# A change to a kernel

A Trainium2 kernel in raw Bass. Each change is traced through the code before it is run; then its result is given, and at the end why.

## The inputs

The reference program's inputs, by name, type and shape:

~~~text
x: float32 [32, 128, 128]
ctx_1024: float32 [32, 77, 128]
g_xattn: float32 [1]
g_ffn: float32 [1]
L0_xattn_w_q: float32 [128, 128]
L0_xattn_w_k: float32 [128, 128]
L0_xattn_w_v: float32 [128, 128]
L0_xattn_w_o: float32 [128, 128]
L0_ffn_sW1: float32 [1, 128, 512]
L0_ffn_sb1: float32 [1, 512]
L0_ffn_sW2: float32 [1, 512, 128]
L0_ffn_sb2: float32 [1, 128]
L0_ffn_rW1: float32 [15, 128, 256]
L0_ffn_rb1: float32 [15, 256]
L0_ffn_rW2: float32 [15, 256, 128]
L0_ffn_rb2: float32 [15, 128]
L0_ffn_gW: float32 [128, 15]
L0_ffn_gb: float32 [15]
~~~

## The kernel

This version passes the check below. Parts that the changes do not touch are left out, as marked.

~~~python
import math
from contextlib import ExitStack
import concourse.bass as bass
from concourse import mybir
P = 128
F32 = mybir.dt.float32
F32R = mybir.dt.float32r
I32 = mybir.dt.int32
U32 = mybir.dt.uint32
ALU = mybir.AluOpType
ACT = mybir.ActivationFunctionType
AX = mybir.AxisListType
EPS = 1e-5
def flamingo_kernel(nc, x, ctxT, g_xattn, g_ffn, wqT, wkT, wvT, woT, w1_chunks, b1_cols, sW2, packs, b2, sb2,
                    gW, gb, ident, picks, consts, out):
    B, S, D = x.shape
    KP = ctxT.shape[1] // B
    KV = KP - 1
    H, DK = 16, 8
    HQ = 4
    HG = H // HQ
    GR = HQ * DK
    KS = 3 * GR
    KT = KS + HQ
    QIN, KIN = 4 * 16, 3 * HQ * 16
    GB = 4
    NG = B // GB
    GT = GB * S
    GK = GB * KP
    EP = gW.shape[1]
    E = EP - 1
    NCH = w1_chunks.shape[1]
    CR, CS = 2, 4
    K = 3
    SCALE = float(DK) ** -0.5
    HALF = NG // 2
    BT = HALF * GT
    BLK = 256
    BC = BLK // P
    NB = BT * K // BLK + E - 1
    NU = 2 * NB
    NW = -(-NB // 3)
    NX = NY = 4
    AREA = 4096
    SPARE = (E - 1) * AREA + BT + 2 * BLK
    HALF_ROWS = (E + 1) * AREA
    WPK = packs.shape[2]
    VP = 64
    ROUTE = 13
    PIECES = -(-NCH // 4)
    TABLE_AT = HALF * GB + 9
    xd = nc.dram_tensor("rows_by_expert", [2 * HALF_ROWS, D], F32)
    qd = nc.dram_tensor("q_split", [2, P, 2, GT], F32)
    kd = nc.dram_tensor("k_split", [2, P, 2, GK], F32)
    yd = [nc.dram_tensor(f"outs_by_block{h}", [NB * BLK, D], F32) for h in range(2)]
    with ExitStack() as ctx:
        def sb(name, shape, dt=F32):
            return ctx.enter_context(nc.sbuf_tensor(name, shape, dt))
        def sem(name):
            return ctx.enter_context(nc.semaphore(name))
        x_all = sb("x_all", [P, B, D])
        xn2_all = sb("xn2_all", [P, B, D])
# ... lines 63 to 72 left out
        after = con[:, 0:P]
# ... lines 74 to 77 left out
        before = con[:, at + 3 * E:at + 4 * E]
# ... lines 79 to 86 left out
        ident_r = sb("ident_r", [P, P], F32R)
        half_pow = sb("half_pow", [P, GB])
        euler = sb("euler", [P, 1])
        gelu_probe = sb("gelu_probe", [P, 2])
        gates = sb("gates", [P, 2])
        tanh_g = sb("tanh_g", [P, 2])
        zeros = sb("zeros", [P, 4 * D])
        stats1 = sb("stats1", [P, GB, 6])
        stats2 = sb("stats2", [P, 2 * GB, 6])
        mv1, mv2 = (sb(n, [P, GB, 2]) for n in ("mv1", "mv2"))
        var1, rstd1, shift1, var2, rstd2, shift2 = (sb(n, [P, GB]) for n in ("var1", "rstd1", "shift1", "var2", "rstd2", "shift2"))
        zero_rows = sb("zero_rows", [P, P], F32R)
        xn = sb("xn", [P, GB, D])
        xnT = sb("xnT", [P, GT])
        q_parts = sb("q_parts", [P, 2, GT], F32R)
        k_parts = sb("k_parts", [P, 2, GK], F32R)
        q_stack = sb("q_stack", [P, 2, HG, GT], F32R)
        k_heads = sb("k_heads", [P, 2, HG, HQ, GB, KP], F32R)
        w1_ring = sb("w1_ring", [P, NX, 2, CR, P], F32R)
        max_cols = sb("max_cols", [P, 2, H], F32R)
        v_pad = sb("v_pad", [P, 2, GB * H // 2 * VP])
# ... lines 108 to 133 left out
        block_words = sb("block_words", [1, 2 * NW], I32)
        block_expert = sb("block_expert", [1, 2 * 3 * NW], I32)
        pad_row = sb("pad_row", [1, 2 * E], I32)
        moved = sb("moved", [P, 2, E])
        where = sb("where", [P, GB * HALF // 2, K, E])
        move = sb("move", [P, GB * HALF // 2, K])
        back_row = sb("back_row", [P, NG, GB * K], I32)
        k_flat = k_heads[:].rearrange("p u g h b k -> p (u g h b k)")
        s_hi, s_lo = ([k_flat[:, 2 * m * GT + r * GT:2 * m * GT + (r + 1) * GT] for r in range(2)] for m in range(2))
        picks_raw = xn2_all[KS:KT, 0:10, :].rearrange("p t d -> p (t d)")[:, 0:HQ * GK]
        picks_r = w1_ring[KS:KT].rearrange("p r m c f -> p (r m c f)")[:, 0:HQ * GK]
        w1_now = [w1_ring[:, r] for r in range(NX)]
        q_flat = q_parts[:].rearrange("p m t -> p (m t)")
        xs_hi, xs_lo = ([q_flat[:, (2 * m + r) * BLK:(2 * m + r + 1) * BLK] for r in range(2)] for m in range(2))
        raw_flat = w_raw[:].rearrange("p r c f -> p (r c f)")
        x_rows = [raw_flat[:, r * BLK:(r + 1) * BLK].rearrange("p (c d) -> p c d", c=BC) for r in range(NX)]
        pack_now = [xn[:].rearrange("p b d -> p (b d)")[:, 0:WPK], xnT[:, 0:WPK], k_parts[:].bitcast(F32).rearrange("p m k -> p (m k)")[:, 0:WPK],
                    ctx_buf[:].rearrange("p u k -> p (u k)")[:, 0:WPK]]
        p_flat = probs[:].rearrange("p r t -> p (r t)")
        b2_all = p_flat[:, 0:E * D]
# ... lines 154 to 158 left out
        GBACK = GB * K * D
        back_k = k_flat[:, 4 * GT:4 * GT + 5 * GBACK].bitcast(F32)
        back_q = q_stack[:].bitcast(F32).rearrange("p u g t -> p (u g t)")
        back = [b.rearrange("p (m d) -> p m d", m=GB * K) for b in [v_flat[:, r * GBACK:(r + 1) * GBACK] for r in range(2)]
                + [back_k[:, r * GBACK:(r + 1) * GBACK] for r in range(5)] + [back_q[:, 0:GBACK]]]
        mixed = v_flat[:, 2 * GBACK:2 * GBACK + GT].rearrange("p (b d) -> p b d", b=GB)
        psum = ctx.enter_context(nc.psum_tensor("psum", [P, 8, 512], F32))
        s_ps = [psum[:, 0, :], psum[:, 1, :]]
        st_ps = [psum[:, 2, :], psum[:, 3, :]]
        m_ps = psum[0:HQ, 4, :]
        a_ps = psum[:, 6, :]
        t_ps = psum[:, 7, 0:2 * S]
        onT_ps = psum[:, 7, 2 * S:3 * S]
        y_ps = psum[:, 7, 3 * S:4 * S]
        t_heads = t_ps.rearrange("q (s c) -> q s c", c=32)
        w_in = sem("w_in")
        k_weight_in = sem("k_weight_in")
        gate_in = sem("gate_in")
        b2_in = sem("b2_in")
# ... lines 178 to 191 left out
        q0_in = [sem(f"q0_{b}_in") for b in range(GB)]
        q00_in = [sem(f"q00_{hg}_in") for hg in range(HG)]
        q_zeroed = sem("q_zeroed")
        k0_rest_in = sem("k0_rest_in")
        q_sent = sem("q_sent")
        k_sent = sem("k_sent")
        pads_ready = sem("pads_ready")
        zeroed = sem("zeroed")
        v_zeroed = sem("v_zeroed")
        picks_raw_in = sem("picks_raw_in")
        picks_round = sem("picks_round")
        picks_in = [sem(f"picks{u}_in") for u in range(2)]
        k_zeroed = sem("k_zeroed")
        probs_zeroed = [sem(f"probs{u}_zeroed") for u in range(2)]
        id_ready = sem("id_ready")
        tanh_done = sem("tanh_done")
        small_split = sem("small_split")
        sb2_scaled = sem("sb2_scaled")
        ln1_step = sem("ln1_step")
        ln1_rstd = sem("ln1_rstd")
# ... lines 212 to 225 left out
        mT_done = sem("mT_done")
        m_ready = sem("m_ready")
# ... lines 228 to 285 left out
        MOE_IN = 6 * 16
        def front_bank(g, j):
            return psum[:, (5, 6, 7, 4)[j] if g == 0 else (0, 6, 7, 5)[j] if g == 1 else 5, :]
        def rank_ps(r):
            return psum[:, 6 if r < NG - 2 else 5, 256:256 + GB * EP]
        def logit_ps(r):
            return psum[:, 6 if r < NG - 2 else 5, 320:320 + GB * EP]
        table_ps = psum[:, 5, 384:512]
        def k_loaded(g):
            return (g // 2 + 1) * KIN - (HQ * 16 if g % 2 == 0 else 0)
        def q_loaded(g):
            return (g // 2 + g % 2) * QIN - 16 * (g % 2)
        @block.sync
        def _(sp):
            def load_x(g):
                sp.dma_start(x_all[:, g * GB:(g + 1) * GB, :], x[g * GB:(g + 1) * GB, :, :].rearrange("b t d -> t b d")).then_inc(x_in[g], 16)
            def load_ctx(g):
                if g >= 2:
                    sp.wait_ge(v_done, g - 1)
                sp.dma_start(ctx_buf[:, g % 2, :], ctxT[:, g * GK:(g + 1) * GK]).then_inc(ctx_in[g % 2], 16)
            def send_k(g):
                sp.wait_ge(k_lo_ready, g + 1)
                if g >= 2:
                    sp.wait_ge(k_in[g % 2], k_loaded(g - 2))
                if g == 2:
                    sp.wait_ge(k0_rest_in, HQ * 16)
                sp.dma_start(kd[g % 2], k_parts[:].bitcast(F32)).then_inc(k_sent, 16)
            def load_k(g, first, end):
                if g >= 2:
                    sp.wait_ge(st_done, (g - 1) * GB * HG)
                sp.wait_ge(k_sent, (g + 1) * 16)
                for n in range(first, end):
                    r, hh = divmod(n, HQ)
                    sp.dma_start(k_heads[r * GR + hh * DK:r * GR + (hh + 1) * DK, g % 2, :, hh].bitcast(F32).rearrange("p g b k -> p g (b k)"),
                                 kd[g % 2].rearrange("(g h p) m c -> m h p g c", g=HG, h=HQ)[r // 2, hh]).then_inc(k_in[g % 2], 16)
            def send_q(g):
                sp.wait_ge(q_lo_ready, g + 1)
                if g == 2:
                    for b in range(1, GB):
                        sp.wait_ge(q0_in[b], 3 * 16)
                elif g >= 3:
                    sp.wait_ge(q_in[g % 2], q_loaded(g - 2))
                sp.dma_start(qd[g % 2], q_parts[:].bitcast(F32)).then_inc(q_sent, 16)
            def zero_q(g, done):
                sp.dma_start(q_stack[KS:KT, g % 2].bitcast(F32).rearrange("p g (b s) -> p (g b) s", b=GB), zero_rows[KS:KT, :].bitcast(F32).unsqueeze(1).broadcast_to([HQ, HG * GB, S])
                             ).then_inc(done, 16)
            def direct_q(hg):
                for r, m in enumerate((0, 1, 0)):
                    sp.dma_start(q_stack[r * GR:(r + 1) * GR, 0, hg, 0:S].bitcast(F32), q_parts[hg * GR:(hg + 1) * GR, m, 0:S].bitcast(F32)).then_inc(q00_in[hg], 16)
            def first_q(b):
                sp.wait_ge(q_sent, 16)
                for r, m in enumerate((0, 1, 0)):
                    sp.dma_start(q_stack[r * GR:(r + 1) * GR, 0, :, b * S:(b + 1) * S].bitcast(F32), qd[0].rearrange("(g p) m t -> m p g t", g=HG)[m, :, :, b * S:(b + 1) * S]
                                 ).then_inc(q0_in[b], 16)
            def load_q(g):
                if g >= 2:
                    sp.wait_ge(st_done, (g - 1) * GB * HG)
                if g >= 2:
                    zero_q(g, q_in[g % 2])
                sp.wait_ge(q_sent, (g + 1) * 16)
                for r, m in enumerate((0, 1, 0)):
                    sp.dma_start(q_stack[r * GR:(r + 1) * GR, g % 2].bitcast(F32), qd[g % 2].rearrange("(g p) m t -> m p g t", g=HG)[m]
                                 ).then_inc(q_in[g % 2], 16)
            def load_w1(p):
                ends = min(p * 4 + 4, NCH)
                sp.dma_start(w_raw[:, p % 2, 0:ends - p * 4, :], w1_chunks[:, p * 4:ends, :]).then_inc(w_raw_in[p % 2], 16)
            def pad_rows(h, e):
                row = sp.value_load(pad_row[0:1, h * E + e:h * E + e + 1], min_val=0, max_val=2 * HALF_ROWS - BLK)
                sp.dma_start(xd[bass.ds(row, BLK), :].rearrange("(p c) d -> p (c d)", c=BC), zeros[:, 0:BC * D]).then_inc(pads_in[h], 16)
            codes = {}
            def load_rows(u):
# ... lines 357 to 373 left out
            def load_pack(u):
                if u == 0:
                    sp.wait_ge(xT_done, NG)
                    sp.wait_ge(q_done, NG)
                    sp.wait_ge(v_done, NG)
                    sp.wait_ge(k_sent, NG * 16)
                if u >= NX:
                    sp.wait_ge(l2_done, u - NX + 1)
                sp.dma_start(pack_now[u % NX], packs[bass.ds(codes[u] // (AREA // BLK), 1), :, :].rearrange("e p f -> p (e f)")).then_inc(pack_in[u % NX], 16)
            load_x(0)
            load_ctx(0)
            sp.dma_start(picks_raw, picks).then_inc(picks_raw_in, 16)
            for dst, src in ((w_kT, wkT), (ident_sb, ident)):
                sp.dma_start(dst[:], src).then_inc(k_weight_in, 16)
            load_x(1)
            sp.dma_start(w_qT[:], wqT).then_inc(w_in, 16)
            load_ctx(1)
            for dst, src in ((w_vT, wvT), (w_oT, woT)):
                sp.dma_start(dst[:], src).then_inc(w_in, 16)
            sp.dma_start(gates[:, 0:1], g_xattn.rearrange("(a b) -> a b", a=1).partition_broadcast(P)).then_inc(gate_in, 16)
            sp.dma_start(gates[:, 1:2], g_ffn.rearrange("(a b) -> a b", a=1).partition_broadcast(P)).then_inc(gate_in, 16)
            def load_picks(u):
                sp.wait_ge(picks_round, 1)
                sp.dma_start(k_heads[KS:KT, u].bitcast(F32).rearrange("p g h b k -> p g (h b k)"), picks_r.bitcast(F32).unsqueeze(1).broadcast_to([HQ, HG, HQ * GK])
                             ).then_inc(picks_in[u], 16)
            send_k(0)
            sp.wait_ge(k_zeroed, 1)
            load_picks(0)
            load_k(0, 0, 6)
            sp.wait_ge(q_lo_ready, 1)
            for hg in range(2, HG):
                direct_q(hg)
            send_k(1)
            load_x(2)
            first_q(1)
# ... lines 409 to 449 left out
            def store_rows(u):
                half, v = divmod(u, NB)
                sp.wait_ge(y_ready, u + 1)
                sp.dma_start(yd[half][v * BLK:(v + 1) * BLK, :].rearrange("(p c) d -> p c d", c=BC), y_rows[u % NY]).then_inc(rows_out[u % NY], 16)
# ... lines 454 to 472 left out
            sp.wait_ge(out_done, (NG - 1 + GB) * 16)
        @block.gpsimd
        def _(pool):
            pool.memset(half_pow[:], -0.5)
            pool.memset(euler[:], math.e)
            pool.memset(zeros[:], 0.0).then_inc(zeroed, 1)
            pool.memset(chosen[:].bitcast(F32), 0.0)
            pool.memset(seen[:].bitcast(F32), 0.0)
            pool.memset(ones_r[:].bitcast(F32), 1.0).then_inc(zeroed, 1)
            pool.wait_ge(zeroed, 2)
            nc.gpsimd.tensor_copy(zero_rows[:], zeros[:, 0:P]).then_inc(zeroed, 1)
            def pow1(g):
                pool.wait_ge(ln1_step, 3 * g + 3)
                if g >= 1:
                    pool.wait_ge(xn_ready, g * GB)
                nc.gpsimd.tensor_tensor(rstd1[:], var1[:], half_pow[:], ALU.pow).then_inc(ln1_rstd, 1)
            def pow2(r):
                pool.wait_ge(ln2_step, 2 * r + 2)
                if r >= 1:
                    pool.wait_ge(xn2_ready, r * GB)
                nc.gpsimd.tensor_tensor(rstd2[:], var2[:], half_pow[:], ALU.pow).then_inc(ln2_rstd, 1)
            def scatter(r, first, end):
                half = r // HALF
                if first == 0:
                    pool.wait_ge(rows_placed, r + 1)
                for m in range(first, end):
                    nc.gpsimd.indirect_dma_start(xd[:, :], bass.IndirectOffsetOnAxis(ap=row_of[:, r, m:m + 1], axis=0),
                                                 xn2_all[:, r * GB + m // K, :], None).then_inc(scattered[half], 16)
            def trail_w1(p):
                chunks = slice(p * 4, min(p * 4 + 4, NCH))
                pool.wait_ge(w1_lead, p + 1)
                nc.gpsimd.tensor_tensor(w1[:, 1, chunks, :], w_raw[:, p % 2, 0:chunks.stop - p * 4, :], w1[:, 0, chunks, :].bitcast(F32),
                                        ALU.subtract).then_inc(w1_ready, 1)
                if p + 2 < PIECES:
                    ends = min(p * 4 + 12, NCH)
                    pool.wait_ge(w1_ready, p + 1)
                    nc.gpsimd.dma_start(w_raw[:, p % 2, 0:ends - p * 4 - 8, :], w1_chunks[:, p * 4 + 8:ends, :]).then_inc(w_raw_next[p % 2], 16)
            pool.memset(k_heads[:, 0, 0:2].bitcast(F32), 0.0)
            pow1(0)
            pool.memset(k_heads[:, 0, 2:HG].bitcast(F32), 0.0).then_inc(k_zeroed, 1)
            pool.wait_ge(k_zeroed, 1)
            pool.memset(q_stack[KS:P].bitcast(F32), 0.0).then_inc(q_zeroed, 1)
            pool.wait_ge(q_zeroed, 1)
            pow1(1)
            pool.wait_ge(k_sent, 16)
            for hh in range(HQ):
                pool.dma_start(k_heads[2 * GR + hh * DK:2 * GR + (hh + 1) * DK, 0, :, hh].bitcast(F32).rearrange("p g b k -> p g (b k)"),
                               kd[0].rearrange("(g h p) m c -> m h p g c", g=HG, h=HQ)[1, hh]).then_inc(k0_rest_in, 16)
            pool.wait_ge(ln1_rstd, 2)
            pool.memset(k_heads[:, 1].bitcast(F32), 0.0).then_inc(k_zeroed, 1)
            pool.wait_ge(k_zeroed, 2)
            pool.memset(probs[P // 2:P, 1], 0.0).then_inc(probs_zeroed[1], 1)
# ... lines 525 to 547 left out
            def gather(n):
# ... lines 549 to 561 left out
                nc.gpsimd.indirect_dma_start(back[j][:, k * GB + b, :], None, yd[half][:, :],
                                             bass.IndirectOffsetOnAxis(ap=back_row[:, j, b * K + k:b * K + k + 1], axis=0)).then_inc(back_in[j] if j < NG - 1 else last_in[b], 16)
            def pow_logits(r, first, end):
                pool.wait_ge(route_step, r * ROUTE + 4)
                ins = nc.gpsimd.tensor_tensor(expd[:, first:end], euler[:].unsqueeze(2).broadcast_to([P, end - first, E + K]), shifted[:, first:end], ALU.pow)
                if end == GB:
                    ins.then_inc(soft_exp, 1)
# ... lines 569 to 590 left out
        def _(act):
            def lead_k(g):
                act.wait_ge(k_done, g + 1)
                if g >= 1:
                    act.wait_ge(k_sent, g * 16)
                nc.scalar.activation(k_parts[:, 0, :], front_bank(g, 0)[:, 0:GK], ACT.Copy).then_inc(k_hi_ready, 1)
            def xT_leaves(g):
                act.wait_ge(xT_done, g + 1)
                nc.scalar.activation(xnT[:], front_bank(g, 1), ACT.Copy).then_inc(xT_out, 1)
            def lead_q(g):
                act.wait_ge(q_done, g + 1)
                if g >= 1:
                    act.wait_ge(q_sent, g * 16)
                if g == 1:
                    for hg in range(HG):
                        act.wait_ge(q00_in[hg], 3 * 16)
                nc.scalar.activation(q_parts[:, 0, :], front_bank(g, 2), ACT.Copy).then_inc(q_hi_ready, 1)
            def apply1(g, first, end):
                act.wait_ge(shift1_ready, g + 1)
                if g >= 1:
                    act.wait_ge(xT_done, g)
                for b in range(first, end):
                    ins = nc.scalar.activation(xn[:, b, :], x_all[:, g * GB + b, :], ACT.Identity, bias=shift1[:, b:b + 1], scale=rstd1[:, b:b + 1])
                ins.then_inc(xn_ready, end - first)
            def apply2(r, first, end):
                act.wait_ge(shift2_ready, r + 1)
                for b in range(first, end):
                    ins = nc.scalar.activation(xn2_all[:, r * GB + b, :], x_all[:, r * GB + b, :], ACT.Identity, bias=shift2[:, b:b + 1], scale=rstd2[:, b:b + 1])
                ins.then_inc(xn2_ready, end - first)
            def lead_x2(r):
                act.wait_ge(x2T_done, r + 1)
                nc.scalar.activation(x2_hi[:], psum[:, 5, :], ACT.Copy).then_inc(x2_hi_ready, 1)
            def exp_logits(r):
                act.wait_ge(route_step, r * ROUTE + 4)
                nc.scalar.activation(expd[:], shifted[:], ACT.Exp).then_inc(soft_exp, 1)
            def max_rows(n):
                act.wait_ge(mT_done, n + 1)
                b, u = n % GB, n // GB % 2
                nc.scalar.activation(q_stack[KS:KT, u, :, b * S:(b + 1) * S], m_ps.rearrange("h (g s) -> h g s", g=HG), ACT.Copy).then_inc(m_ready, 1)
            def exps(n, hg):
                act.wait_ge(st_done, n * HG + hg + 1)
                if n < 2 and hg == 0:
                    act.wait_ge(probs_zeroed[n], 1)
                if hg == 0 and n >= 2:
                    act.wait_ge(av_done, n - 1)
                nc.scalar.activation(probs[0:KV, n % 2, hg * 512:(hg + 1) * 512], st_ps[hg % 2][0:KV, :], ACT.Exp, scale=SCALE).then_inc(exp_done, 1)
            def oT_leaves(n):
                act.wait_ge(av_done, n + 1)
                if n >= 2:
                    act.wait_ge(t1_done, n - 1)
                nc.scalar.activation(oT[:, n % 2, :], a_ps[:, 0:2 * S], ACT.Copy).then_inc(oT_ready, 1)
            def onT_leaves(n):
                act.wait_ge(t2_done, n + 1)
                if n >= 2:
                    act.wait_ge(wo_done, n - 1)
                nc.scalar.activation(onT[:, n % 2, :], onT_ps, ACT.Copy).then_inc(onT_ready, 1)
            def lead_w1(p):
                chunks = slice(p * 4, min(p * 4 + 4, NCH))
                act.wait_ge(w_raw_in[p % 2] if p < 2 else w_raw_next[p % 2], max(p // 2, 1) * 16)
                nc.scalar.activation(w1[:, 0, chunks, :], w_raw[:, p % 2, 0:chunks.stop - p * 4, :], ACT.Copy).then_inc(w1_lead, 1)
            act.wait_ge(picks_raw_in, 16)
            nc.scalar.activation(picks_r, picks_raw, ACT.Copy).then_inc(picks_round, 1)
            apply1(0, 0, GB)
            lead_k(0)
            xT_leaves(0)
            act.wait_ge(k_sent, 16)
            act.wait_ge(k_zeroed, 1)
            for hh in range(2, HQ):
                act.dma_start(k_heads[GR + hh * DK:GR + (hh + 1) * DK, 0, :, hh].bitcast(F32).rearrange("p g b k -> p g (b k)"),
                              kd[0].rearrange("(g h p) m c -> m h p g c", g=HG, h=HQ)[0, hh]).then_inc(k_in[0], 16)
            lead_q(0)
            lead_k(1)
            act.wait_ge(q_lo_ready, 1)
            for hg in range(2):
                for r, m in enumerate((0, 1, 0)):
                    act.dma_start(q_stack[r * GR:(r + 1) * GR, 0, hg, 0:S].bitcast(F32), q_parts[hg * GR:(hg + 1) * GR, m, 0:S].bitcast(F32)).then_inc(q00_in[hg], 16)
            act.dma_start(qd[0], q_parts[:].bitcast(F32)).then_inc(q_sent, 16)
            apply1(1, 0, GB)
            nc.scalar.activation(ident_r[:], ident_sb[:], ACT.Copy).then_inc(id_ready, 1)
            xT_leaves(1)
            act.wait_ge(gate_in, 32)
# ... lines 672 to 709 left out
            def lead_rows(u):
                act.wait_ge(turned, u + 1)
                if u >= 2:
                    act.wait_ge(l1_done, (u - 1) * CR)
                nc.scalar.activation(xs_hi[u % 2], psum[:, u % 2, 0:BLK], ACT.Copy).then_inc(xs_hi_ready, 1)
            def gelu(u):
                if u >= 2:
                    act.wait_ge(l2_done, u - 1)
                act.wait_ge(pack_in[u % NX], (u // NX + 1) * 16)
                for c in range(CR):
                    act.wait_ge(l1_done, u * CR + c + 1)
                    nc.scalar.activation(hid[u % 2][:, c, :], psum[:, 2 + c, 0:BLK], ACT.Gelu,
                                         bias=pack_now[u % NX][:, WPK - CR + c:WPK - CR + c + 1]).then_inc(gelu_done, 1)
            def pad_rows(h, e):
                row = act.value_load(pad_row[0:1, h * E + e:h * E + e + 1], min_val=0, max_val=2 * HALF_ROWS - BLK)
                act.dma_start(xd[bass.ds(row, BLK), :].rearrange("(p c) d -> p (c d)", c=BC), zeros[:, 0:BC * D]).then_inc(pads_in[h], 16)
            lead_rows(0)
            lead_rows(1)
# ... lines 728 to 745 left out
            def lead_shared(j):
                act.wait_ge(s_turned, j + 1)
                if j >= 2:
                    act.wait_ge(s_l1, (j - 1) * CS)
                nc.scalar.activation(s_hi[j % 2], psum[:, j % 2, :], ACT.Copy).then_inc(s_hi_ready, 1)
# ... lines 751 to 769 left out
        def _(dve):
            def tile(n):
                return x_all[:, n, :]
            def stats1_of(g):
                dve.wait_ge(x_in[g], 16)
                for b in range(GB):
                    ins = nc.vector.bn_stats(stats1[:, b, :], tile(g * GB + b))
                ins.then_inc(ln1_step, 1)
            def var1_of(g):
                dve.wait_ge(ln1_step, 3 * g + 1)
                for b in range(GB):
                    ins = nc.vector.bn_aggr(mv1[:, b, :], stats1[:, b, :])
                ins.then_inc(ln1_step, 1)
                dve.wait_ge(ln1_step, 3 * g + 2)
                nc.vector.tensor_scalar(var1[:], mv1[:, :, 1:2].rearrange("p b a -> p (b a)"), EPS, None, ALU.add).then_inc(ln1_step, 1)
            def shift1_of(g):
                dve.wait_ge(ln1_rstd, g + 1)
                if g >= 1:
                    dve.wait_ge(xn_ready, g * GB)
                nc.vector.scalar_tensor_tensor(shift1[:], mv1[:, :, 0:1].rearrange("p b a -> p (b a)"), -1.0, rstd1[:], ALU.mult, ALU.mult).then_inc(shift1_ready, 1)
            def trail_k(g):
                dve.wait_ge(k_hi_ready, g + 1)
                nc.vector.tensor_tensor(k_parts[:, 1, :], front_bank(g, 0)[:, 0:GK], k_parts[:, 0, :].bitcast(F32), ALU.subtract).then_inc(k_lo_ready, 1)
            def trail_q(g):
                dve.wait_ge(q_hi_ready, g + 1)
                nc.vector.tensor_tensor(q_parts[:, 1, :], front_bank(g, 2), q_parts[:, 0, :].bitcast(F32), ALU.subtract).then_inc(q_lo_ready, 1)
            def v_leaves(g):
                dve.wait_ge(v_done, g + 1)
                if g >= 2:
                    dve.wait_ge(av_done, (g - 1) * GB)
                nc.vector.tensor_copy(v_pad[0:KV, g % 2, :].rearrange("k (h c) -> k h c", c=VP // 2)[:, :, 0:DK],
                                      front_bank(g, 3)[0:KV, :].rearrange("k (h d) -> k h d", d=DK)).then_inc(v_out, 1)
            def maxima(n, hg):
                if hg == 0 and n >= 2:
                    dve.wait_ge(mT_done, n - 1)
                dve.wait_ge(s_done, n * HG + hg + 1)
                nc.vector.tensor_reduce(max_cols[:, n % 2, hg * HQ:(hg + 1) * HQ],
                                        s_ps[hg % 2][:, 0:HQ * KP].rearrange("q (h k) -> q h k", h=HQ), AX.X, ALU.max).then_inc(max_done, 1)
            def invert(n):
                dve.wait_ge(t1_done, n + 1)
                nc.vector.reciprocal(r_den[:], t_heads[:, :, 2 * DK:2 * DK + 2]).then_inc(r_ready, 1)
            def normalise(n):
                dve.wait_ge(r_ready, n + 1)
                if n >= 2:
                    dve.wait_ge(t2_done, n - 1)
                nc.vector.tensor_tensor(on[:, n % 2, :].rearrange("q (s h d) -> q s h d", h=2, d=DK),
                                        t_heads[:, :, 0:2 * DK].rearrange("q s (h d) -> q s h d", d=DK),
                                        r_den[:].unsqueeze(3).broadcast_to([P, H // 2, 2, DK]), ALU.mult).then_inc(on_ready, 1)
            def residual(n):
                dve.wait_ge(wo_done, n + 1)
                nc.vector.scalar_tensor_tensor(tile(n), y_ps, tanh_g[:, 0:1], tile(n), ALU.mult, ALU.add).then_inc(x1_done, 1)
            def stats2_of(n):
                dve.wait_ge(x1_done, n + 1)
                nc.vector.bn_stats(stats2[:, n % (2 * GB), :], tile(n)).then_inc(stats2_done, 1)
            def var2_of(r):
                dve.wait_ge(stats2_done, (r + 1) * GB)
                for b in range(GB):
                    ins = nc.vector.bn_aggr(mv2[:, b, :], stats2[:, r % 2 * GB + b, :])
                ins.then_inc(ln2_step, 1)
                dve.wait_ge(ln2_step, 2 * r + 1)
                nc.vector.tensor_scalar(var2[:], mv2[:, :, 1:2].rearrange("p b a -> p (b a)"), EPS, None, ALU.add).then_inc(ln2_step, 1)
            def shift2_of(r):
                dve.wait_ge(ln2_rstd, r + 1)
                if r >= 1:
                    dve.wait_ge(xn2_ready, r * GB)
                nc.vector.scalar_tensor_tensor(shift2[:], mv2[:, :, 0:1].rearrange("p b a -> p (b a)"), -1.0, rstd2[:], ALU.mult, ALU.mult).then_inc(shift2_ready, 1)
            def trail_x2(r):
                dve.wait_ge(x2_hi_ready, r + 1)
                nc.vector.tensor_tensor(x2_lo[:], psum[:, 5, :], x2_hi[:].bitcast(F32), ALU.subtract).then_inc(x2_lo_ready, 1)
            def add_bias(r):
                dve.wait_ge(lg_done, r + 1)
                nc.vector.tensor_tensor(logits[:], logit_ps(r).rearrange("p (b e) -> p b e", b=GB)[:, :, 0:E],
                                        gb_bc[:].unsqueeze(1).broadcast_to([P, GB, E]), ALU.add).then_inc(route_step, 1)
            def choose(r):
                largest(r)
                indices(r)
            def largest(r):
                dve.wait_ge(route_step, r * ROUTE + 1)
                for b in range(GB):
                    ins = nc.vector.max(top[:, b, :], logits[:, b, :])
                ins.then_inc(route_step, 1)
            def indices(r):
                done = r * ROUTE
                dve.wait_ge(route_step, done + 2)
                for b in range(GB):
                    ins = nc.vector.max_index(top_at[:, r, b, :], top[:, b, :], logits[:, b, :])
                ins.then_inc(route_step, 1)
                nc.vector.tensor_tensor(shifted[:, :, 0:E], logits[:], top[:, :, 0:1].broadcast_to([P, GB, E]), ALU.subtract)
                nc.vector.tensor_tensor(shifted[:, :, E:E + K], top[:, :, 0:K], top[:, :, 0:1].broadcast_to([P, GB, K]), ALU.subtract).then_inc(route_step, 1)
            def place(r):
                mark(r)
                weigh(r)
            def mark(r):
                done = r * ROUTE
                dve.wait_ge(route_step, done + 4)
                nc.vector.tensor_tensor(picked[:], expert_iota.unsqueeze(1).unsqueeze(1).broadcast_to([P, GB, K, E]),
                                        top_at[:, r, :, 0:K].unsqueeze(3).broadcast_to([P, GB, K, E]), ALU.is_equal).then_inc(route_step, 1)
                dve.wait_ge(route_step, done + 5)
                with nc.allow_low_precision(reason="zeros and ones"):
                    nc.vector.tensor_reduce(chosen[:, r % 2, :, 0:E], picked[:].rearrange("p b k e -> p b e k"), AX.X, ALU.add).then_inc(route_step, 1)
# ... lines 870 to 884 left out
            def add_base_row(r):
                dve.wait_ge(rank_done, r + 1)
                nc.vector.tensor_tensor(rank[:], rank_ps(r).rearrange("p (b e) -> p b e", b=GB)[:, :, 0:E],
                                        expert_base[r // HALF].unsqueeze(1).broadcast_to([P, GB, E]), ALU.add).then_inc(route_step, 1)
            def rows(r):
                done = r * ROUTE
                dve.wait_ge(route_step, done + 12)
                nc.vector.tensor_tensor(placed[:], picked[:], rank[:].unsqueeze(2).broadcast_to([P, GB, K, E]), ALU.mult).then_inc(route_step, 1)
                dve.wait_ge(route_step, done + 13)
                with nc.allow_low_precision(reason="whole numbers"):
                    nc.vector.tensor_reduce(row_of[:, r, :].rearrange("p (b k) -> p b k", b=GB), placed[:], AX.X, ALU.add).then_inc(rows_placed, 1)
# ... lines 896 to 921 left out
            def trail_rows(u):
                dve.wait_ge(xs_hi_ready, u + 1)
                nc.vector.tensor_tensor(xs_lo[u % 2], psum[:, u % 2, 0:BLK], xs_hi[u % 2].bitcast(F32), ALU.subtract).then_inc(xs_lo_ready, 1)
            expert_of = {}
            def stage(u):
                half, v = divmod(u, NB)
                if v == 0:
                    dve.wait_ge(table_ready, 3 * (half + 1))
                e = dve.value_load(block_expert[0:1, half * 3 * NW + v:half * 3 * NW + v + 1], min_val=0, max_val=E - 1)
                expert_of[u] = e
                if u >= NX:
                    dve.wait_ge(l1_done, (u - NX + 1) * CR)
                nc.vector.tensor_copy(w1_now[u % NX], w1[:, :, bass.ds(e * CR + CS, CR), :]).then_inc(staged, 1)
            def rows_result(u):
                dve.wait_ge(l2_done, u + 1)
                if u >= NY:
                    dve.wait_ge(rows_out[u % NY], u // NY * 16)
                if u == 0:
                    dve.wait_ge(b2_in, 16)
                nc.vector.tensor_tensor(y_rows[u % NY], psum[:, 4 + u % 2 * 2, 0:BLK].rearrange("p (c d) -> p c d", c=BC),
                                        b2_all[:, bass.ds(expert_of[u] * D, D)].unsqueeze(1).broadcast_to([P, BC, P]), ALU.add).then_inc(y_ready, 1)
# ... lines 943 to 1041 left out
            def add_base(j):
                dve.wait_ge(xn2_ready, (j + 1) * GB)
                dve.wait_ge(sb2_scaled, 1)
                group = x_all[:, j * GB:(j + 1) * GB, :]
                nc.vector.tensor_tensor(group, group, sb2_bc[:].unsqueeze(1).broadcast_to([P, GB, D]), ALU.add).then_inc(base_added, 1)
            def combine_last(b):
                j, t = NG - 1, B - GB + b
                dve.wait_ge(last_in[b], K * 16)
                dve.wait_ge(s_added, NG)
                for k in range(K):
                    if k >= 1:
                        dve.wait_ge(combined, j * K + b * K + k)
                    nc.vector.scalar_tensor_tensor(x_all[:, t, :], back[j][:, k * GB + b, :], gate_of[:, t, k:k + 1], x_all[:, t, :],
                                                   ALU.mult, ALU.add).then_inc(combined, 1)
# ... lines 1056 to 1117 left out
            def trail_shared(j):
                dve.wait_ge(s_hi_ready, j + 1)
                nc.vector.tensor_tensor(s_lo[j % 2], psum[:, j % 2, :], s_hi[j % 2].bitcast(F32), ALU.subtract).then_inc(s_lo_ready, 1)
            def add_shared(j):
                dve.wait_ge(s_l2, j + 1)
                if j >= 1:
                    dve.wait_ge(s_added, j)
                group = slice(j * GB, (j + 1) * GB)
                nc.vector.tensor_tensor(mixed, psum[:, 4 + j % 2 * 2, :].rearrange("p (b d) -> p b d", b=GB), xn2_all[:, group, :], ALU.add).then_inc(s_mixed, 1)
                dve.wait_ge(s_mixed, j + 1)
                if j == 0:
                    dve.wait_ge(base_added, NG)
                nc.vector.scalar_tensor_tensor(x_all[:, group, :], mixed, tanh_g[:, 1:2], x_all[:, group, :], ALU.mult, ALU.add).then_inc(s_added, 1)
# ... lines 1131 to 1142 left out
        def _(pe):
            def front_k(g):
                pe.wait_ge(ctx_in[g % 2], (g // 2 + 1) * 16)
                if g >= 2:
                    pe.wait_ge(q_lo_ready, g + 1)
                nc.tensor.matmul(front_bank(g, 0)[:, 0:GK], w_kT[:], ctx_buf[:, g % 2, :], start=True, stop=True).then_inc(k_done, 1)
            def front_x(g):
                pe.wait_ge(xn_ready, (g + 1) * GB)
                if g == 1:
                    pe.wait_ge(xT_out, 1)
                elif g >= 2:
                    pe.wait_ge(v_out, g)
                for b in range(GB):
                    ins = nc.tensor.transpose(front_bank(g, 1)[:, b * S:(b + 1) * S], xn[:, b, :], ident_sb[:])
                ins.then_inc(xT_done, 1)
            def front_q(g):
                pe.wait_ge(xT_out, g + 1)
                if g == 1:
                    pe.wait_ge(q_lo_ready, 1)
                nc.tensor.matmul(front_bank(g, 2), w_qT[:], xnT[:], start=True, stop=True).then_inc(q_done, 1)
            def front_v(g):
                if g == 1:
# ... lines 1165 to 1173 left out
            def scores(n, hg):
# ... lines 1175 to 1184 left out
                if b == 0 and hg == 0:
                    pe.wait_ge(k_in[g % 2], k_loaded(g))
                    if g == 0:
                        pe.wait_ge(k0_rest_in, HQ * 16)
                if n == 0:
                    pe.wait_ge(q00_in[hg], 3 * 16)
# ... lines 1191 to 1193 left out
                    pe.wait_ge(max_done, n * HG + hg - 1)
                nc.tensor.matmul(s_ps[hg % 2][:, 0:HQ * KP].rearrange("q (h k) -> q h k", h=HQ), q_stack[:, g % 2, hg, b * S:(b + 1) * S],
                                 k_heads[:, g % 2, hg, :, b], start=True, stop=True).then_inc(s_done, 1)
            def turn_max(n):
                pe.wait_ge(max_done, n * HG + HG)
                if n == 0:
                    pe.wait_ge(v_out, 1)
                else:
                    pe.wait_ge(m_ready, n)
                for hg in range(HG):
                    ins = nc.tensor.matmul(m_ps[:, hg * S:(hg + 1) * S], max_cols[:, n % 2, hg * HQ:(hg + 1) * HQ], ident_r[:], start=True, stop=True)
                ins.then_inc(mT_done, 1)
            def scores_t(n, hg):
                b, g = n % GB, n // GB
                if hg == 0:
                    pe.wait_ge(m_ready, n + 1)
                if n * HG + hg >= 2:
                    pe.wait_ge(exp_done, n * HG + hg - 1)
                for hh in range(HQ):
                    ins = nc.tensor.matmul(st_ps[hg % 2][0:KV, hh * S:(hh + 1) * S], k_heads[:, g % 2, hg, hh, b, 0:KV],
                                           q_stack[:, g % 2, hg, b * S:(b + 1) * S], start=True, stop=True)
                ins.then_inc(st_done, 1)
# ... lines 1216 to 1231 left out
            def turn_o(n):
                pe.wait_ge(oT_ready, n + 1)
                if n == 0:
                    pe.wait_ge(q_lo_ready, 2)
                else:
                    pe.wait_ge(x1_done, n)
                for half in range(2):
                    ins = nc.tensor.transpose(t_ps[:, half * S:(half + 1) * S], oT[:, n % 2, half * S:(half + 1) * S], ident_sb[:])
                ins.then_inc(t1_done, 1)
            def turn_on(n):
                pe.wait_ge(on_ready, n + 1)
                nc.tensor.transpose(onT_ps, on[:, n % 2, :], ident_sb[:]).then_inc(t2_done, 1)
            def project(n):
                pe.wait_ge(onT_ready, n + 1)
                nc.tensor.matmul(y_ps, onT[:, n % 2, :], w_oT[:], start=True, stop=True).then_inc(wo_done, 1)
            def turn_x2(r):
                pe.wait_ge(xn2_ready, (r + 1) * GB)
# ... lines 1249 to 1281 left out
            def table(h, step):
                ps = table_ps
                if step == 0:
                    pe.wait_ge(route_step, (HALF * (h + 1) - 1) * ROUTE + 12)
                    nc.tensor.matmul(ps[0:2, 16:16 + EP], ones_r[:, 0:2], seen[:, (h + 1) * HALF, :], start=True, stop=True)
                    nc.tensor.matmul(ps[0:EP, 0:2], seen[:, (h + 1) * HALF, :], ones_r[:, 0:2], start=True, stop=True).then_inc(counted, 1)
                elif step == 1:
                    pe.wait_ge(counts_out, h + 1)
# ... lines 1290 to 1311 left out
            def turn_rows(u):
                pe.wait_ge(rows_in[u % NX], (u // NX + 1) * 16)
                if u >= 2:
                    pe.wait_ge(xs_lo_ready, u - 1)
                for c in range(BC):
                    ins = nc.tensor.transpose(psum[:, u % 2, c * P:(c + 1) * P], x_rows[u % NX][:, c, :], ident_sb[:])
                ins.then_inc(turned, 1)
# ... lines 1319 to 1337 left out
            for t in range(B):
# ... lines 1339 to 1380 left out
                if o == 2 and g >= 2:
                    if g == 2:
                        pe.wait_ge(zeroed, 2)
                    ranks(g - 2)
                if o == 3 and g >= 1:
# ... lines 1386 to 1419 left out
            def turn_shared(j):
                if j >= 2:
                    pe.wait_ge(s_lo_ready, j - 1)
                for b in range(GB):
                    ins = nc.tensor.transpose(psum[:, j % 2, b * S:(b + 1) * S], xn2_all[:, j * GB + b, :], ident_sb[:])
                ins.then_inc(s_turned, 1)
            def layer1_shared(j):
                pe.wait_ge(s_lo_ready, j + 1)
                for c in range(CS):
                    if j >= 1:
                        pe.wait_ge(s_gelu, (j - 1) * CS + c + 1)
                    elif c < CR:
                        pe.wait_ge(gelu_done, NU * CR)
                    ps = psum[:, (2, 3, 5, 7)[c], :]
                    nc.tensor.matmul(ps, w1[:, 0, c, :], s_hi[j % 2], start=True, stop=False)
                    nc.tensor.matmul(ps, w1[:, 0, c, :], s_lo[j % 2], start=False, stop=False)
                    nc.tensor.matmul(ps, w1[:, 1, c, :], s_hi[j % 2], start=False, stop=True).then_inc(s_l1, 1)
            def layer2_shared(j):
                pe.wait_ge(s_gelu, (j + 1) * CS)
                if j >= 2:
                    pe.wait_ge(s_mixed, j - 1)
                else:
                    pe.wait_ge(y_ready, NU)
                for b in range(GB):
                    for c in range(CS):
                        ins = nc.tensor.matmul(psum[:, 4 + j % 2 * 2, b * P:(b + 1) * P], hid_s[j % 2][:, c, b * P:(b + 1) * P],
                                               w2_shared[:, c, :], start=c == 0, stop=c == CS - 1)
                ins.then_inc(s_l2, 1)
            turn_shared(0)
            turn_shared(1)
            layer1_shared(0)
            for j in range(NG):
                if j + 2 < NG:
                    turn_shared(j + 2)
                if j + 1 < NG:
                    layer1_shared(j + 1)
                layer2_shared(j)
_INS = ["x", "ctxT", "g_xattn", "g_ffn", "wqT", "wkT", "wvT", "woT", "w1_chunks", "b1_cols", "sW2", "packs", "b2", "sb2",
        "gW", "gb", "ident", "picks", "consts"]
def kernel(**inputs):
    import numpy as np
    import concourse.bacc as bacc
    from concourse.bass_utils import run_bass_kernel_spmd
    data = {k.replace("L0_xattn_", "").replace("L0_ffn_", ""): np.asarray(v) for k, v in inputs.items()}
    ctx = data.pop("ctx_1024")
    ctx = np.concatenate([ctx, ctx[:, -1:]], axis=1)
    data["ctxT"] = ctx.transpose(2, 0, 1).reshape(ctx.shape[2], -1)
    for n in "qkvo":
        data[f"w{n}T"] = data.pop(f"w_{n}").T
    d = data["sW1"].shape[1]
    experts = data["gW"].shape[1]
    data["w1_chunks"] = np.concatenate([w.reshape(len(w), d, -1, P).transpose(1, 0, 2, 3).reshape(d, -1, P) for w in (data["sW1"], data["rW1"])], axis=1)
    data["sW2"] = data["sW2"].reshape(-1, d)
    data["b1_cols"] = np.concatenate([b.reshape(-1, P) for b in (data["sb1"], data["rb1"])]).T
    w2 = data["rW2"].reshape(experts, 2, P, d).transpose(0, 2, 1, 3).reshape(experts, P, 2 * d)
    data["b2"] = data["rb2"].reshape(-1)
    b1 = data["rb1"].reshape(experts, 2, P).transpose(0, 2, 1)
    data["packs"] = np.concatenate([w2, b1], axis=2)
    data["packs"] = np.concatenate([data["packs"], np.zeros_like(data["packs"][:1])])
    data["ident"] = np.eye(P, dtype=np.float32)
    rows = np.arange(P)
    heads = np.arange(4)[None]
    data["picks"] = np.repeat(-1.0 * (rows[:4, None] == heads), 4 * ctx.shape[1], axis=1).astype(np.float32)
    data["gW"] = np.concatenate([data["gW"], np.zeros((d, 1), np.float32)], axis=1)
    half = data["x"].shape[0] * data["x"].shape[1] // 2
    size = 256
    per = half // size
    blocks = -(-(half * 3 // size + experts - 1) // 3) * 3
    real = rows < experts * per
    after = rows[:, None] < rows[None]
    expert_rows = (rows[:, None] == rows[None] // per) & real[None] & (rows[:, None] < experts)
    iota = np.broadcast_to(np.arange(experts), (P, experts))
    before = rows[:, None] // per < np.arange(experts)[None]
    floor = np.where(real, rows % per * size, 1 << 24)
    area = 4096
    vals = (rows // per * area + rows % per * size - ((experts - 1) * area + half + 2 * size)) // size
    slots = np.broadcast_to(np.arange(blocks), (P, blocks))
    data["consts"] = np.concatenate([after, expert_rows, iota, iota * area, (iota + experts + 1) * area, before,
                                     np.stack([floor, vals, rows // per - (experts - 1)], axis=1), slots], axis=1).astype(np.float32)
    nc = bacc.Bacc("TRN2", target_bir_lowering=False, num_devices=1)
    arrays, args = {}, []
    for name in _INS:
        a = np.ascontiguousarray(data[name])
        arrays[f"in_{name}"] = a
        args.append(nc.dram_tensor(f"in_{name}", a.shape, mybir.dt.from_np(a.dtype), kind="ExternalInput").ap())
    shape = data["x"].shape
    args.append(nc.dram_tensor("out_0", shape, F32, kind="ExternalOutput").ap())
    flamingo_kernel(nc, *args)
    r = run_bass_kernel_spmd(nc, [arrays], core_ids=[0])
    return r.results[0]["out_0"]
~~~

## The check

Each version is built for the chip and then run in the instruction-level simulator with its race detector on. The run must end, and the outputs must be finite and agree with the reference within bounds. A version can fail by a data race, a semaphore race, a deadlock, NaN or inf, wrong values, a read of memory that it has not written, or a refusal by the build. The simulator fills memory that was never written with NaN and refuses most reads of bytes that still belong to an earlier tile. The race detector takes semaphore waits and drains, with what follows from them, as order. Queue order serves between TensorE's matmuls and transposes, except in the row-tile case below; on another engine it does not order a compute instruction's write after an earlier compute instruction's read, whatever the distance. It also counts as data races, when nothing orders them, two engines on one PSUM bank and 32-partition quadrant, reads included; two matmuls from different row tiles of one tiling mode into one bank and quadrant; and two Pool instructions in which different Q7 cores both read or both write the same 16 partitions, the cores being counted from each operand's start partition. A wait on an engine's compute instruction covers its earlier compute instructions. Most reads of SBUF or PSUM bytes last written under another tensor's name are refused, padding included.

## Change 1, to the kernel above

~~~diff
--- before.py
+++ after.py
@@ -12,7 +12,7 @@
 AX = mybir.AxisListType
 EPS = 1e-5
 def flamingo_kernel(nc, x, ctxT, g_xattn, g_ffn, wqT, wkT, wvT, woT, w1_chunks, b1_cols, sW2, packs, b2, sb2,
-                    gW, gb, ident, picks, consts, out):
+                    gW, gb, ident, consts, out):
     B, S, D = x.shape
     KP = ctxT.shape[1] // B
     KV = KP - 1
@@ -21,7 +21,7 @@
     HG = H // HQ
     GR = HQ * DK
     KS = 3 * GR
-    KT = KS + HQ
+    KT = KS + H
     QIN, KIN = 4 * 16, 3 * HQ * 16
     GB = 4
     NG = B // GB
@@ -50,6 +50,7 @@
     PIECES = -(-NCH // 4)
     TABLE_AT = HALF * GB + 9
     xd = nc.dram_tensor("rows_by_expert", [2 * HALF_ROWS, D], F32)
+    pd = nc.dram_tensor("max_picks", [H * (H + 1) * GK], F32)
     qd = nc.dram_tensor("q_split", [2, P, 2, GT], F32)
     kd = nc.dram_tensor("k_split", [2, P, 2, GK], F32)
     yd = [nc.dram_tensor(f"outs_by_block{h}", [NB * BLK, D], F32) for h in range(2)]
@@ -95,7 +96,7 @@
         stats2 = sb("stats2", [P, 2 * GB, 6])
         mv1, mv2 = (sb(n, [P, GB, 2]) for n in ("mv1", "mv2"))
         var1, rstd1, shift1, var2, rstd2, shift2 = (sb(n, [P, GB]) for n in ("var1", "rstd1", "shift1", "var2", "rstd2", "shift2"))
-        zero_rows = sb("zero_rows", [P, P], F32R)
+        zero_rows = sb("zero_rows", [P, GT], F32R)
         xn = sb("xn", [P, GB, D])
         xnT = sb("xnT", [P, GT])
         q_parts = sb("q_parts", [P, 2, GT], F32R)
@@ -140,8 +141,7 @@
         back_row = sb("back_row", [P, NG, GB * K], I32)
         k_flat = k_heads[:].rearrange("p u g h b k -> p (u g h b k)")
         s_hi, s_lo = ([k_flat[:, 2 * m * GT + r * GT:2 * m * GT + (r + 1) * GT] for r in range(2)] for m in range(2))
-        picks_raw = xn2_all[KS:KT, 0:10, :].rearrange("p t d -> p (t d)")[:, 0:HQ * GK]
-        picks_r = w1_ring[KS:KT].rearrange("p r m c f -> p (r m c f)")[:, 0:HQ * GK]
+        minus = w1_ring[0:H].rearrange("p r m c f -> p (r m c f)")[:, 0:GK]
         w1_now = [w1_ring[:, r] for r in range(NX)]
         q_flat = q_parts[:].rearrange("p m t -> p (m t)")
         xs_hi, xs_lo = ([q_flat[:, (2 * m + r) * BLK:(2 * m + r + 1) * BLK] for r in range(2)] for m in range(2))
@@ -165,7 +165,7 @@
         psum = ctx.enter_context(nc.psum_tensor("psum", [P, 8, 512], F32))
         s_ps = [psum[:, 0, :], psum[:, 1, :]]
         st_ps = [psum[:, 2, :], psum[:, 3, :]]
-        m_ps = psum[0:HQ, 4, :]
+        m_ps = psum[0:H, 4, 0:S]
         a_ps = psum[:, 6, :]
         t_ps = psum[:, 7, 0:2 * S]
         onT_ps = psum[:, 7, 2 * S:3 * S]
@@ -198,8 +198,8 @@
         pads_ready = sem("pads_ready")
         zeroed = sem("zeroed")
         v_zeroed = sem("v_zeroed")
-        picks_raw_in = sem("picks_raw_in")
-        picks_round = sem("picks_round")
+        picks_zeroed = sem("picks_zeroed")
+        picks_laid = sem("picks_laid")
         picks_in = [sem(f"picks{u}_in") for u in range(2)]
         k_zeroed = sem("k_zeroed")
         probs_zeroed = [sem(f"probs{u}_zeroed") for u in range(2)]
@@ -327,8 +327,7 @@
                     sp.wait_ge(q_in[g % 2], q_loaded(g - 2))
                 sp.dma_start(qd[g % 2], q_parts[:].bitcast(F32)).then_inc(q_sent, 16)
             def zero_q(g, done):
-                sp.dma_start(q_stack[KS:KT, g % 2].bitcast(F32).rearrange("p g (b s) -> p (g b) s", b=GB), zero_rows[KS:KT, :].bitcast(F32).unsqueeze(1).broadcast_to([HQ, HG * GB, S])
-                             ).then_inc(done, 16)
+                sp.dma_start(q_stack[KS:KT, g % 2].bitcast(F32), zero_rows[KS:KT, :].bitcast(F32).unsqueeze(1).broadcast_to([H, HG, GT])).then_inc(done, 16)
             def direct_q(hg):
                 for r, m in enumerate((0, 1, 0)):
                     sp.dma_start(q_stack[r * GR:(r + 1) * GR, 0, hg, 0:S].bitcast(F32), q_parts[hg * GR:(hg + 1) * GR, m, 0:S].bitcast(F32)).then_inc(q00_in[hg], 16)
@@ -382,9 +381,11 @@
                 sp.dma_start(pack_now[u % NX], packs[bass.ds(codes[u] // (AREA // BLK), 1), :, :].rearrange("e p f -> p (e f)")).then_inc(pack_in[u % NX], 16)
             load_x(0)
             load_ctx(0)
-            sp.dma_start(picks_raw, picks).then_inc(picks_raw_in, 16)
             for dst, src in ((w_kT, wkT), (ident_sb, ident)):
                 sp.dma_start(dst[:], src).then_inc(k_weight_in, 16)
+            sp.wait_ge(zeroed, 3)
+            sp.dma_start(pd[0:H * H * GK].rearrange("(p c k) -> p c k", p=P, k=GK), zero_rows[:, 0:GK].bitcast(F32).unsqueeze(1).broadcast_to([P, H * H // P, GK])
+                         ).then_inc(picks_zeroed, 16)
             load_x(1)
             sp.dma_start(w_qT[:], wqT).then_inc(w_in, 16)
             load_ctx(1)
@@ -393,9 +394,11 @@
             sp.dma_start(gates[:, 0:1], g_xattn.rearrange("(a b) -> a b", a=1).partition_broadcast(P)).then_inc(gate_in, 16)
             sp.dma_start(gates[:, 1:2], g_ffn.rearrange("(a b) -> a b", a=1).partition_broadcast(P)).then_inc(gate_in, 16)
             def load_picks(u):
-                sp.wait_ge(picks_round, 1)
-                sp.dma_start(k_heads[KS:KT, u].bitcast(F32).rearrange("p g h b k -> p g (h b k)"), picks_r.bitcast(F32).unsqueeze(1).broadcast_to([HQ, HG, HQ * GK])
+                sp.wait_ge(picks_laid, 16)
+                sp.dma_start(k_heads[KS:KT, u].bitcast(F32).rearrange("p g h b k -> p (g h b k)"), pd[0:H * H * GK].rearrange("(h c) -> h c", h=H)
                              ).then_inc(picks_in[u], 16)
+            sp.wait_ge(picks_zeroed, 16)
+            sp.dma_start(pd[:].rearrange("(h c) -> h c", h=H)[:, 0:GK], minus.bitcast(F32)).then_inc(picks_laid, 16)
             send_k(0)
             sp.wait_ge(k_zeroed, 1)
             load_picks(0)
@@ -479,8 +482,8 @@
             pool.memset(chosen[:].bitcast(F32), 0.0)
             pool.memset(seen[:].bitcast(F32), 0.0)
             pool.memset(ones_r[:].bitcast(F32), 1.0).then_inc(zeroed, 1)
-            pool.wait_ge(zeroed, 2)
-            nc.gpsimd.tensor_copy(zero_rows[:], zeros[:, 0:P]).then_inc(zeroed, 1)
+            pool.memset(minus.bitcast(F32), -1.0)
+            pool.memset(zero_rows[:].bitcast(F32), 0.0).then_inc(zeroed, 1)
             def pow1(g):
                 pool.wait_ge(ln1_step, 3 * g + 3)
                 if g >= 1:
@@ -626,7 +629,7 @@
             def max_rows(n):
                 act.wait_ge(mT_done, n + 1)
                 b, u = n % GB, n // GB % 2
-                nc.scalar.activation(q_stack[KS:KT, u, :, b * S:(b + 1) * S], m_ps.rearrange("h (g s) -> h g s", g=HG), ACT.Copy).then_inc(m_ready, 1)
+                nc.scalar.activation(q_stack[KS:KT, u, :, b * S:(b + 1) * S], m_ps.unsqueeze(1).broadcast_to([H, HG, S]), ACT.Copy).then_inc(m_ready, 1)
             def exps(n, hg):
                 act.wait_ge(st_done, n * HG + hg + 1)
                 if n < 2 and hg == 0:
@@ -648,8 +651,6 @@
                 chunks = slice(p * 4, min(p * 4 + 4, NCH))
                 act.wait_ge(w_raw_in[p % 2] if p < 2 else w_raw_next[p % 2], max(p // 2, 1) * 16)
                 nc.scalar.activation(w1[:, 0, chunks, :], w_raw[:, p % 2, 0:chunks.stop - p * 4, :], ACT.Copy).then_inc(w1_lead, 1)
-            act.wait_ge(picks_raw_in, 16)
-            nc.scalar.activation(picks_r, picks_raw, ACT.Copy).then_inc(picks_round, 1)
             apply1(0, 0, GB)
             lead_k(0)
             xT_leaves(0)
@@ -1200,9 +1201,7 @@
                     pe.wait_ge(v_out, 1)
                 else:
                     pe.wait_ge(m_ready, n)
-                for hg in range(HG):
-                    ins = nc.tensor.matmul(m_ps[:, hg * S:(hg + 1) * S], max_cols[:, n % 2, hg * HQ:(hg + 1) * HQ], ident_r[:], start=True, stop=True)
-                ins.then_inc(mT_done, 1)
+                nc.tensor.matmul(m_ps, max_cols[:, n % 2, :], ident_r[:], start=True, stop=True).then_inc(mT_done, 1)
             def scores_t(n, hg):
                 b, g = n % GB, n // GB
                 if hg == 0:
@@ -1455,7 +1454,7 @@
                     layer1_shared(j + 1)
                 layer2_shared(j)
 _INS = ["x", "ctxT", "g_xattn", "g_ffn", "wqT", "wkT", "wvT", "woT", "w1_chunks", "b1_cols", "sW2", "packs", "b2", "sb2",
-        "gW", "gb", "ident", "picks", "consts"]
+        "gW", "gb", "ident", "consts"]
 def kernel(**inputs):
     import numpy as np
     import concourse.bacc as bacc
@@ -1478,8 +1477,6 @@
     data["packs"] = np.concatenate([data["packs"], np.zeros_like(data["packs"][:1])])
     data["ident"] = np.eye(P, dtype=np.float32)
     rows = np.arange(P)
-    heads = np.arange(4)[None]
-    data["picks"] = np.repeat(-1.0 * (rows[:4, None] == heads), 4 * ctx.shape[1], axis=1).astype(np.float32)
     data["gW"] = np.concatenate([data["gW"], np.zeros((d, 1), np.float32)], axis=1)
     half = data["x"].shape[0] * data["x"].shape[1] // 2
     size = 256
~~~

### Trace

1. Hunks in order.
- Signature, `_INS` and host: the `picks` input goes.
- `KT = KS + HQ` becomes `KS + H`: rows 96:112 instead of 96:100.
- New DRAM tensor `pd`, H*(H+1)*GK = 272*GK elements.
- `zero_rows` [P,128] becomes [P,512]: +1536 bytes per partition.
- `picks_raw` (in `xn2_all`) and `picks_r` (in `w1_ring` 96:100) go; `minus` is `w1_ring[0:16]`, GK wide.
- `m_ps`: psum[0:4, 4, 0:512] becomes psum[0:16, 4, 0:128].
- Semaphores `picks_raw_in`, `picks_round` become `picks_zeroed`, `picks_laid`.
- `zero_q`: destination [16, HG, GT].
- SP: a wait on `zeroed` 3, a zero DMA into `pd`, a DMA of `minus`, and `load_picks` reads `pd`.
- Pool: `wait_ge(zeroed, 2)` and the copy go; two memsets arrive.
- `max_rows`: broadcast input. ACT loses one wait and one copy.
- `turn_max`: four matmuls become one.

2. Sizes. The old `picks_raw` held HQ*GK in 10*128 = 1280 elements, so GK <= 320 and KP <= 80. `zero_rows[:, 0:GK]` fits 512. `minus` fits the ring's 4*2*2*128 = 2048 elements. The SBUF total cannot be formed, since many allocations are left out; growth is 1.5 KiB.

3. Does the `pd` pattern give the right matrix? The zero DMA covers 256*GK as p=128, c=2, k=GK: 128*2 = 256 blocks, all covered. `pd[:].rearrange("(h c) -> h c", h=H)[:, 0:GK]` has rows of 17*GK, so -1 goes to blocks 17*h. Read back with rows of 16 blocks, block 17*h is row h, column h. For h=0 it is block 0; for h=7 it is block 119 = 7*16+7; for h=15 it is block 255, the last one inside 256. Blocks 256:272 are never written and never read. Destination `k_heads[KS:KT, u]` flattened as (g h b k) is head*GK + b*KP + k, so row 96+h holds -1 exactly for head h.

4. Who orders the writes and reads of `pd`? `sp.wait_ge(zeroed, 3)` precedes the zero DMA; `zeroed` gets 1 at `zeros`, 1 at `ones_r`, 1 at `zero_rows`, so 3 is the last Pool memset and covers the earlier `minus` memset. `sp.wait_ge(picks_zeroed, 16)` orders the overlapping -1 write after the zeros land; `sp.wait_ge(picks_laid, 16)` orders both loads after that. A single DMA increments each semaphore, by 16, so no wait can be met by another's share.

5. Deadlock at SP start? The Pool memsets up to `zeroed` 3 wait for nothing. `x` group 0, `ctx` group 0, `w_kT` and `ident_sb` are issued before the wait. `picks_zeroed` needs only SP's own DMA. `send_k(0)` then waits on `k_lo_ready`, fed by PE, ACT and DVE from those loads. No cycle.

6. The `w1_ring` bytes: are they safe against `stage`? `stage(0)` writes all 128 partitions of the ring's first slot on DVE after `table_ready` 3, which follows routing and attention of the first half. Attention's use of the picks needs `picks_in`, whose DMA was issued after `picks_laid` 16, when the read of `minus` had finished. The wait for `picks_in` in `scores` sits in left-out lines, untouched by the diff. Reader and writers use the one name `w1_ring`. `w1_ring` has no other early user in the printed lines.

7. Contraction with 16 rows. `scores` reads all 128 partitions. Rows 96:112 of `q_stack` must be zero there: for groups 0 and 1, `pool.memset(q_stack[KS:P]...)` covers 96:128. For g >= 2, `zero_q` writes `q_stack[96:112, u]`, source `zero_rows[96:112, 0:512]` broadcast over HG=4, shapes [16,4,512] both sides. Its 16 increments count in `q_in` as before, and QIN = 4*16 still means one zero plus three loads. It waits `st_done` (g-1)*16, so at g=2 all four tiles of group 0 have been read. Rows 112:128 stay zero in both operands.

8. Maxima. The matmul takes `max_cols[:, n % 2, :]`, [128,16], against `ident_r` [128,128]; the output [16,128] fits bank 4. Waiting `max_done` >= n*4+4 covers all four column groups: n=0 gives 4, n=5 gives 24. Output row h is the maximum of head h. `max_rows` copies [16, HG, S] with a step of 0 over HG, from partition 0 to partition 96, on ACT, which may read PSUM; the output names each element once. In `scores_t`, head (hg, hh) multiplies row 96+4*hg+hh by -1 and the other fifteen by 0, giving s - max. Each row is finite, so no 0*inf arises.

9. Bank 4 handover: `turn_max(0)` waits `v_out` 1, then later ones wait `m_ready` n; `max_rows` waits `mT_done` n+1. One matmul with one increment keeps the count. Its columns 0:128 are all written before they are read, with `start=True`.

10. `k_heads` rows 96:112: `load_picks(0)` follows `wait_ge(k_zeroed, 1)`, whose instruction covers both memsets of buffer 0. `load_k` touches rows 0:96 only. The call of `load_picks(1)` is in left-out lines, with its surroundings unchanged.

11. Removed waits. ACT's `picks_raw_in` guarded the removed copy, and the DMA that raised it goes too. Pool's `wait_ge(zeroed, 2)` also stood between `pool.memset(half_pow[:], -0.5)` and `pow1(0)`, which reads `half_pow`. What orders this now? `pow1(0)` waits `ln1_step` 3, from DVE, which comes from `x_in[0]`, issued before SP's `zeroed` wait. No printed semaphore chain remains for this read after write on Pool. Between the two stand seven Pool memsets: `euler`, `zeros`, `chosen`, `seen`, `ones_r`, `minus`, `zero_rows`, then `k_heads[:, 0, 0:2]`, which makes eight.

12. Does step 11 race? Both operands span partitions 0:128 from partition 0, so each Q7 core reads the 16 partitions it wrote itself. The Trainium skill says that core k starts instruction N+1 only after its own share of N, and that the stale case is partitions written by a different core. The stated check denies queue order explicitly for a write after an earlier read; this is the opposite pair. The value is sound on the machine, while the detector's view is the open risk. `euler` is read much later, after `k_zeroed` waits.

13. New Pool pairs: `minus` starts at partition 0 with 16 rows, core 0; `stage` is on DVE. `zero_rows` is written once, from partition 0. A zero memset through a float32 view of an F32R tensor has the form that `k_heads` and `ones_r` use, and 0 and -1 are exact in any rounding.

14. Weighing. Layout, counts, banks and DMA order all close. The riskiest new access is the read of `half_pow` in `pow1(0)` without a semaphore; same-core program order closes it on the machine, and a detector demanding a wait would report a data race first. The `pd` accesses close on `sp.wait_ge(picks_zeroed, 16)` and `sp.wait_ge(picks_laid, 16)`. The forecast is a pass, with a data race as the main alternative.

Verdict before the run: it passes the check (chance of passing: 71 in 100).

### Result

The version failed with a data race.

~~~text
RaceCondition: Single-core race (core 0)
READ(half_pow) without proper synchronization with prior op WRITE(half_pow) which is Pool instruction #5, but this READ is only synchronized with Pool instructions through #4.
Prior Instruction I-2569 :  PL Memset out=[dt.float32@half_pow_set:[[4, 128], [1, 4]]] mode=Const constant=3204448256 
Current Instruction I-2579 :  PL TensorTensor wait:S[ln1_step]>=3 out=[dt.float32@rstd1_set:[[4, 128], [1, 4]]] in=[dt.float32@var1_set:[[4, 128], [1, 4]], dt.float32@half_pow_set:[[4, 128], [1, 4]]] op=AluOpType.pow  update:S[ln1_rstd]++1
~~~

## Trying a fix

Step 11 found it, and step 12 excused it. The message's `half_pow` write is Pool #5; `pow1(0)`'s wait, `ln1_step` 3, proves Pool only through #4. Removing `pool.wait_ge(zeroed, 2)` lost that proof. Same-core order is not counted, so Pool needs that wait before `pow1(0)`.

~~~diff
--- before.py
+++ after.py
@@ -483,4 +483,5 @@
             pool.memset(seen[:].bitcast(F32), 0.0)
             pool.memset(ones_r[:].bitcast(F32), 1.0).then_inc(zeroed, 1)
+            pool.wait_ge(zeroed, 2)
             pool.memset(minus.bitcast(F32), -1.0)
             pool.memset(zero_rows[:].bitcast(F32), 0.0).then_inc(zeroed, 1)
~~~

The second count on `zeroed` comes from the `ones_r` memset, and a wait on it covers the earlier `half_pow` and `euler` memsets. Both counts come before the wait and depend on nothing else, so no deadlock arises. The third count still covers `minus` and `zero_rows` for SP. No memory is added. The remaining risk is a later fault in the `pd` transfers or in a left-out use of `KT`, hidden by this early stop; a pass is more likely. Chance of passing: 86 in 100.

The patched version passed the check.

The pass confirms the added order between the `half_pow` write and `pow1(0)`, in the check only; the patched version was not run on a chip. The message bounds what the read is synchronized with at Pool #4. The printed chain behind `ln1_step` has no Pool wait, and what covers Pool #1 to #4 is not printed. The wait cures the race, but `minus` and `zero_rows` now also wait for `ones_r`. The same wait directly before `pow1(0)` would spare them, but that placement was not run.

## Why change 1 failed

The check's own statement decides: waits and drains, with what follows from them, make order, and among compute instructions queue order is granted only between TensorE's matmuls and transposes, except for two matmuls from different row tiles of one tiling mode into one bank and quadrant. The message shows that it does not order this Pool read after the earlier Pool write. Before the change, the wait for the `ones_r` increment also protected `half_pow`, because a wait on an engine's compute instruction covers its earlier compute instructions. On the machine the order seems not to be needed: each Q7 core reads its own partitions, and by the Trainium skill a core finishes its share before starting the next instruction.

The trace in hindsight. Step 12 went wrong. It set the pair of step 11 aside because the check "denies queue order explicitly for a write after an earlier read; this is the opposite pair". That left this pair as an open risk because the one stated denial names another pair, although among compute instructions the check limits queue order to TensorE's. Step 14 then put the chip argument above the checker's rule, although the forecast concerns the check.

The count of eight intervening memsets in step 11 is right. The `pd` arithmetic of step 3, the start-up order of step 5 and the maxima counts of step 8 recount correctly, and the patched version passes with those lines unchanged.

To carry over. When a change removes a wait of an engine other than TensorE on its own earlier instructions, list every earlier read and write that the wait also covered, and find for each later access that conflicts with one of them another wait or drain that covers it. Matching Q7 partitions may answer for the chip, but not for this race detector.
